# A change to a kernel

A Trainium2 kernel in raw Bass. Each change is traced through the code before it is run; then its result is given, and at the end why.

## The inputs

The reference program's inputs, by name, type and shape:

~~~text
x: float32 [2, 2048, 512]
ctx_1024: float32 [2, 77, 512]
mask_BxS2_if1: int32 [2, 77]
L0_attn_W_q: float32 [512, 512]
L0_attn_W_k: float32 [512, 512]
L0_attn_W_v: float32 [512, 512]
L0_xattn_Wq: float32 [512, 512]
L0_xattn_Wk: float32 [512, 512]
L0_xattn_Wv: float32 [512, 512]
L0_xattn_Wo: float32 [512, 512]
L0_ffn_w1: float32 [2048, 512]
L0_ffn_b1: float32 [2048]
L0_ffn_w2: float32 [512, 2048]
L0_ffn_b2: float32 [512]
L1_attn_W_q: float32 [512, 512]
L1_attn_W_k: float32 [512, 512]
L1_attn_W_v: float32 [512, 512]
L1_attn_W_o: float32 [512, 512]
L1_attn_beta_param: float32 [16]
L1_xattn_w_sim: float32 [1536]
L1_xattn_b_sim: float32 [1]
L1_xattn_W_qv: float32 [2048, 512]
L1_xattn_b_qv: float32 [512]
L1_ffn_ln_scale: float32 [512]
L1_ffn_ln_bias: float32 [512]
L1_ffn_attn_w: float32 [512, 512]
L1_ffn_attn_b: float32 [512]
L1_ffn_gate_w: float32 [8, 512]
L1_ffn_w1: float32 [8, 512, 2048]
L1_ffn_b1: float32 [8, 2048]
L1_ffn_w2: float32 [8, 2048, 512]
L1_ffn_b2: float32 [8, 512]
L1_ffn_next_w: float32 [512, 512]
L1_ffn_next_b: float32 [512]
~~~

## The kernel

This version passes the check below. Parts that the changes do not touch are left out, as marked.

~~~python
from contextlib import ExitStack
import concourse.bass as bass
from concourse import mybir
F32 = mybir.dt.float32
BF16 = mybir.dt.bfloat16
I32 = mybir.dt.int32
ALU = mybir.AluOpType
ACT = mybir.ActivationFunctionType
AX_X = mybir.AxisListType.X
P = 128
B = 2
S = 2048
# ... lines 13 to 15 left out
N_TILES = B * TB
LN_EPS = 1e-5
def run_stages(eng, stages, n=N_TILES):
    top = max(lag for lag, _ in stages)
    head = top + 2
    def once(i):
        for lag, stage in stages:
            if 0 <= i - lag < n:
                stage((i - lag) // 2, (i - lag) % 2)
    for i in range(head):
        once(i)
    pairs = (n - head) // 2
    if pairs:
        with eng.Fori(0, pairs) as k:
            for u in (0, 1):
                for lag, stage in stages:
                    c = head + u - lag
                    stage(k + c // 2, c % 2)
    for i in range(head + 2 * pairs, n + top):
        once(i)
def reached(eng, sem, h, p, k=1, per=1):
    eng.wait_ge(sem, h * (2 * per) + (p * per + k))
def freed(eng, sem, h, p, k=1, per=1, back=2, n=N_TILES):
    if isinstance(h, int):
        t = min(2 * h + p - back, n - 1)
        if t >= 0:
            eng.wait_ge(sem, t * per + k)
        return
    eng.wait_ge(sem, h * (2 * per) + ((p - back) * per + k))
# ... lines 45 to 66 left out
def l0_attention(nc, d, x, q_hat, gf, ident, ones, minus_half, consts):
    with ExitStack() as ctx:
# ... lines 69 to 95 left out
        mv_ready = ph.sem("mv_ready")
# ... lines 97 to 113 left out
        def _(sp):
# ... lines 115 to 118 left out
            run_stages(sp, [(0, load)])
# ... lines 120 to 122 left out
        def _(pool):
            nc.gpsimd.memset(acc[:], 0.0).then_inc(acc_zero, 1)
            def layernorm_scale(h, p):
                reached(pool, mv_ready, h, p)
# ... lines 127 to 146 left out
            run_stages(pool, [(0, layernorm_scale), (2, norms), (2, add_kv)])
        @block.vector
        def _(dve):
            def normalise(h, p):
# ... lines 151 to 154 left out
                nc.vector.bn_aggr(mv[:, p, :], stats[:, p, :]).then_inc(mv_ready, 1)
# ... lines 156 to 167 left out
            def low_x(h, p):
# ... lines 169 to 177 left out
            run_stages(dve, [(1, low_x), (0, normalise), (0, low_weights), (2, products)])
# ... lines 179 to 182 left out
        def _(act):
# ... lines 184 to 188 left out
            def high_x(h, p):
# ... lines 190 to 203 left out
            run_stages(act, [(1, high_x), (2, square_sums)])
        @block.tensor
        def _(pe):
# ... lines 207 to 212 left out
            def project(h, p):
# ... lines 214 to 225 left out
            run_stages(pe, [(1, transposes), (2, project)])
# ... lines 227 to 236 left out
def l0_cross_attention(nc, d, x, q_hat, gf, ffn_raw, ffn_in, ident, minus_half, eps, consts):
    with ExitStack() as ctx:
# ... lines 239 to 327 left out
        names = ("moved_ready x_moved stats_done mv_ready var_ready rstd_ready xn_ready xnT_psum xnT_ready qT_psum "
                 "qT_ready scores biased top_ready shifted exp_ready total_ready inv_ready probs_ready pT_psum pT_ready "
                 "attnT_psum attnT_ready y_psum x_added").split()
        (moved_ready, x_moved, stats_done, mv_ready, var_ready, rstd_ready, xn_ready, xnT_psum, xnT_ready, qT_psum,
# ... lines 332 to 341 left out
        def _(pool):
# ... lines 343 to 345 left out
            def layernorm_scale(h, p):
                reached(pool, mv_ready, h, p)
# ... lines 348 to 352 left out
            run_stages(pool, [(0, move), (0, layernorm_scale)])
        @block.vector
        def _(dve):
            def statistics(h, p):
# ... lines 357 to 364 left out
                nc.vector.bn_aggr(mv[:, p, :], stats[:, p, :]).then_inc(mv_ready, 1)
            def normalise(h, p):
# ... lines 367 to 398 left out
            run_stages(dve, [(3, divide), (0, statistics), (2, shift), (4, residual), (0, normalise)])
        @block.scalar
        def _(act):
# ... lines 402 to 422 left out
            run_stages(act, [(2, keep_qT), (1, keep_xnT), (3, keep_pT), (3, keep_attnT), (2, exponentials)])
        @block.tensor
        def _(pe):
# ... lines 426 to 478 left out
            run_stages(pe, [(2, queries), (4, out_projection), (2, score), (1, turn_xn), (3, attend)])
# ... lines 480 to 482 left out
def l0_ffn(nc, d, x, store, raw, raw_in, attn_raw, attn_in, ident, ones, minus_half, eps, consts):
    with ExitStack() as ctx:
# ... lines 485 to 563 left out
        names = ("stats_done mv_ready rs_own rx_ready xn_ready top_ready ax_own kx_ready rounded qx_ready qxT_psum "
                 "qxT_ready b2_added h_psum h_biased gelu_done square_done hsquare_own rh_ready toph_ready ah_own "
                 "kh_ready h_rounded qh_ready qhT_psum qhT_ready y_psum x_added made").split()
        (stats_done, mv_ready, rs_own, rx_ready, xn_ready, top_ready, ax_own, kx_ready, rounded, qx_ready, qxT_psum,
# ... lines 568 to 575 left out
        def _(pool):
# ... lines 577 to 580 left out
            def x_roots(h, p):
                v = mv[:, p, 1:2]
                r = [rs[:, p, n:n + 1] for n in range(6)]
                reached(pool, mv_ready, h, p)
# ... lines 585 to 608 left out
            run_stages(pool, [(3, round_h), (0, x_roots), (2, h_root), (2, add_b2)])
        @block.vector
        def _(dve):
            def statistics(h, p):
# ... lines 613 to 616 left out
                nc.vector.bn_aggr(mv[:, p, :], stats[:, p, :]).then_inc(mv_ready, 1)
            def normalise(h, p):
# ... lines 619 to 672 left out
            run_stages(dve, [(1, normalise), (3, scale_h), (2, bias), (0, statistics), (1, quantise), (2, top_h), (4, residual)])
        @block.scalar
        def _(act):
# ... lines 676 to 698 left out
            run_stages(act, [(3, scale_h), (2, gelu), (1, integers_of_x), (2, square), (1, keep_qxT), (3, keep_qhT)])
        @block.tensor
        def _(pe):
            def turn_x(h, p):
# ... lines 703 to 730 left out
            run_stages(pe, [(2, up), (4, down), (1, turn_x), (3, turn_h)])
# ... lines 732 to 748 left out
def l1_attention(nc, d, x, store, raw, raw_in, ident, minus_half, eps, consts):
    with ExitStack() as ctx:
# ... lines 751 to 781 left out
        update = ph.sb("update", [P, 2, DC, CW])
# ... lines 783 to 825 left out
        names = ("stats_done mv_ready var_ready rstd_ready xn_ready xnT_psum xh_ready xl_ready q_psum q_expo q_relu "
# ... lines 827 to 830 left out
        (stats_done, mv_ready, var_ready, rstd_ready, xn_ready, xnT_psum, xh_ready, xl_ready, q_psum, q_expo, q_relu,
# ... lines 832 to 840 left out
        def _(pool):
            def layernorm_scale(h, p):
                reached(pool, mv_ready, h, p)
# ... lines 844 to 852 left out
            run_stages(pool, [(3, remember(0)), (0, layernorm_scale), (3, remember(1))])
        @block.vector
        def _(dve):
            def statistics(h, p):
# ... lines 857 to 860 left out
                nc.vector.bn_aggr(mv[:, p, :], stats[:, p, :]).then_inc(mv_ready, 1)
            def normalise(h, p):
# ... lines 863 to 872 left out
            def low_a(h, p):
# ... lines 874 to 959 left out
            run_stages(dve, [(3, read_memory(0)), (5, low_a), (3, mask_update(0)), (1, low_xn), (4, shift),
                             (3, read_memory(1)), (2, sigma_q), (5, residual), (0, statistics), (3, mask_update(1)),
                             (2, sigma_k), (0, normalise), (4, combine)])
        @block.scalar
        def _(act):
# ... lines 965 to 970 left out
            def high_a(h, p):
# ... lines 972 to 1012 left out
            run_stages(act, [(3, keep_sk), (5, high_a), (2, keep_q), (1, high_xn), (2, keep_k), (4, exponentials),
                             (4, keep_pT), (2, keep_v)])
        @block.tensor
        def _(pe):
            def turn_a(h, p):
# ... lines 1018 to 1125 left out
            run_stages(pe, [(3, turn_sk), (3, read_memory(0)), (5, turn_a), (2, queries), (3, sum_update(0)),
# ... lines 1127 to 1129 left out
def l1_cross_attention(nc, d, x, raw, raw_in, ident, ones, minus_half, eps, consts):
    with ExitStack() as ctx:
# ... lines 1132 to 1203 left out
        def run(near, far):
            with ExitStack() as ctx3:
                q = Phase(nc, ctx3, f"x1{near}{far}")
                names = ("stats_done mv_ready var_ready rstd_ready xc_ready xnT_psum xh_ready xl_ready sim_psum sim_ready "
                         "top_ready exp_ready inv_ready probs_ready pT_psum pT_ready xf_ready hq_psum z_ready zh_ready "
                         "zl_ready b_added y_psum x_added xn_kept").split()
                (stats_done, mv_ready, var_ready, rstd_ready, xc_ready, xnT_psum, xh_ready, xl_ready, sim_psum, sim_ready,
# ... lines 1211 to 1228 left out
                def stages(eng, order):
                    behind = 3 if near is not None and far is not None else 0
                    run_stages(eng, [(lag + (behind if side == NEAR else 0), stage) for side, lag, stage in order
# ... lines 1232 to 1240 left out
                def _(pool):
                    def layernorm_scale(h, p):
                        reached(pool, mv_ready, h, p)
# ... lines 1244 to 1256 left out
                def _(dve):
                    def statistics(h, p):
# ... lines 1259 to 1262 left out
                        nc.vector.bn_aggr(mv[:, p, :], stats[:, p, :]).then_inc(mv_ready, 1)
                    def normalise(h, p):
# ... lines 1265 to 1302 left out
                    stages(dve, [(NEAR, 0, statistics), (NEAR, 1, low_xn), (FAR, 0, divide), (NEAR, 0, normalise),
# ... lines 1304 to 1329 left out
                def _(pe):
# ... lines 1331 to 1355 left out
                    def project(h, p):
# ... lines 1357 to 1367 left out
                    stages(pe, [(NEAR, 1, turn_xn), (FAR, 3, project), (FAR, 2, context_means), (FAR, 1, turn_probs),
# ... lines 1369 to 1478 left out
            for r in range(RING):
                unit(e, k * RING + r, r)
        for f in range(FC - RING * last, FC):
            unit(e, f, f % RING)
    expert(0, False)
    expert(1, False)
    with eng.Fori(2, E - 1) as e:
        expert(e, False)
    expert(E - 1, True)
def at_least(eng, sem, value):
    if not (isinstance(value, int) and value <= 0):
        eng.wait_ge(sem, value)
def l1_ffn(nc, d, x, out, proj_raw, proj_in, ident, minus_half, eps, consts):
    flat = "p c t -> p (c t)"
    with ExitStack() as ctx:
        ph = Phase(nc, ctx, "f1")
        xah = ph.sb("xah", [P, DC, TB, B, P], BF16)
        xal = ph.sb("xal", [P, DC, TB, B, P], BF16)
        proj_h = ph.sb("proj_h", [P, 2, DC, D], BF16)
        proj_l = ph.sb("proj_l", [P, 2, DC, D], BF16)
        INNER, LAST = range(2)
        b1 = ph.sb("b1", [P, E, FC])
        b2 = ph.sb("b2", [P, E, DC])
        last_bias = ph.sb("last_bias", [P, D])
        raw = proj_raw[:].rearrange("p w c n -> p (w c n)").rearrange("p (r n) -> p r n", r=RING)
        raw_in = [ph.sem(f"raw_in{r}") for r in range(RING)]
        v_in = ph.sem("v_in")
        split_loaded(nc, ph, proj_raw, proj_in, proj_h, proj_l)
        with ExitStack() as ctx2:
            q = Phase(nc, ctx2, "f1a")
            ln_scale = q.sb("ln_scale", [P, D])
            ln_bias = q.sb("ln_bias", [P, D])
            attn_bias = q.sb("attn_bias", [1, D])
            bias_h = q.sb("bias_h", [1, D], BF16)
            bias_l = q.sb("bias_l", [1, D], BF16)
            ones_row = q.sb("ones_row", [1, P], BF16)
            stats = q.sb("stats", [P, 2, 6])
            mv = q.sb("mv", [P, 2, 2])
            rs = q.sb("rs", [P, 2, 6])
            xL = q.sb("xL", [P, 2, D])
            xL_copy = q.sb("xL_copy", [P, 2, D])
            xs = q.sb("xs", [P, 2, D])
            xh = q.sb("xh", [P, 2, DC, P], BF16)
            xl = q.sb("xl", [P, 2, DC, P], BF16)
            xa = q.sb("xa", [P, 2, D])
            ps = q.banks()
            psT, psA = (lambda p: ps[:, p]), (lambda p: ps[:, 2 + p])
            psY = lambda p: ps[:, 4 + p]
            q_in = q.sem("q_in")
            names = ("stats_done mv_ready rs_own xL_ready xs_scaled xs_ready xL_kept xT_psum xh_ready xl_ready y_psum "
                     "bias_made xa_ready aT_psum ah_ready al_ready").split()
            (stats_done, mv_ready, rs_own, xL_ready, xs_scaled, xs_ready, xL_kept, xT_psum, xh_ready, xl_ready, y_psum,
             bias_made, xa_ready, aT_psum, ah_ready, al_ready) = (q.sem(n) for n in names)
            block = ctx2.enter_context(nc.Block())
            @block.sync
            def _(sp):
                sp.dma_start(ln_scale[:], d["ln_scale"]).then_inc(q_in, 16)
                sp.dma_start(ln_bias[:], d["ln_bias"]).then_inc(q_in, 16)
                sp.dma_start(attn_bias[:], d["b_f1a"][0:1]).then_inc(q_in, 16)
                sp.dma_start(b1[:], d["b_f1_1"]).then_inc(v_in, 16)
                sp.dma_start(b2[:], d["b_f1_2"]).then_inc(v_in, 16)
                sp.dma_start(last_bias[:], d["b_f1n"]).then_inc(v_in, 16)
                for r in range(RING):
                    sp.dma_start(raw[:, r], d["w_f1"][r]).then_inc(raw_in[r], 16)
            @block.gpsimd
            def _(pool):
                tt = nc.gpsimd.tensor_tensor
                pool.wait_ge(q_in, 48)
                def roots(h, p):
                    v = mv[:, p, 1:2]
                    r = [rs[:, p, n:n + 1] for n in range(6)]
                    reached(pool, mv_ready, h, p)
                    freed(pool, xs_scaled, h, p)
                    steps = [(r[0], v, eps[:], ALU.add), (r[1], r[0], minus_half[:, 0:1], ALU.pow), (r[2], v, r[1], ALU.mult),
                             (r[3], r[2], r[1], ALU.mult), (r[4], r[3], eps[:], ALU.add),
                             (r[5], r[4], minus_half[:, 0:1], ALU.pow)]
                    for n, (to, a, b, op) in enumerate(steps):
                        if n:
                            reached(pool, rs_own, h, p, n, 6)
                        tt(to, a, b, op).then_inc(rs_own, 1)
# ... lines 1559 to 1565 stand in the diff
                dve.wait_ge(q_in, 48)
                nc.vector.tensor_copy(bias_h[:], attn_bias[:]).then_inc(bias_made, 1)
                dve.wait_ge(bias_made, 2)
                nc.vector.tensor_tensor(bias_l[:], attn_bias[:], bias_h[:], ALU.subtract).then_inc(bias_made, 1)
                def statistics(h, p):
# ... lines 1571 to 1579 stand in the diff
                                            ALU.subtract, ALU.mult).then_inc(xL_ready, 1)
                    reached(dve, xL_ready, h, p)
                    reached(dve, rs_own, h, p, 6, 6)
                    freed(dve, xT_psum, h, p)
                    nc.vector.scalar_tensor_tensor(out=xs[:, p], in0=xL[:, p], scalar=rs[:, p, 5:6], in1=ln_scale[:],
                                                   op0=ALU.mult, op1=ALU.mult).then_inc(xs_scaled, 1)
                def low_x(h, p):
                    reached(dve, xh_ready, h, p)
                    freed(dve, y_psum, h, p)
                    nc.vector.tensor_tensor(xl[:, p].rearrange(flat), psT(p), xh[:, p].rearrange(flat),
                                            ALU.subtract).then_inc(xl_ready, 1)
                def add_xL(h, p):
                    reached(dve, y_psum, h, p)
                    reached(dve, xL_kept, h, p)
                    freed(dve, aT_psum, h, p)
                    nc.vector.tensor_tensor(xa[:, p], psY(p), xL_copy[:, p], ALU.add).then_inc(xa_ready, 1)
                def low_a(h, p):
# ... lines 1597 to 1603 stand in the diff
                    reached(act, xT_psum, h, p)
                    freed(act, y_psum, h, p)
                    nc.scalar.copy(xh[:, p].rearrange(flat), psT(p)).then_inc(xh_ready, 1)
                def keep_xL(h, p):
                    reached(act, xL_ready, h, p)
                    freed(act, xa_ready, h, p)
                    nc.scalar.copy(xL_copy[:, p], xL[:, p]).then_inc(xL_kept, 1)
# ... lines 1611 to 1617 stand in the diff
                    for c in range(DC):
                        mm = nc.tensor.transpose(bank[:, c * P:(c + 1) * P], tile[:, c * P:(c + 1) * P], ident[:])
                    return mm
                def turn_x(h, p):
                    reached(pe, xs_ready, h, p)
                    freed(pe, xl_ready, h, p)
                    turn(psT(p), xs[:, p]).then_inc(xT_psum, 1)
                def turn_a(h, p):
                    reached(pe, xa_ready, h, p)
                    freed(pe, al_ready, h, p)
                    turn(psA(p), xa[:, p]).then_inc(aT_psum, 1)
                def project(h, p):
                    reached(pe, xl_ready, h, p)
                    freed(pe, xa_ready, h, p)
                    for n, half in enumerate((bias_h, bias_l)):
                        nc.tensor.matmul(psY(p), ones_row[:], half[:], start=n == 0, stop=False)
                    for n, (s, w) in enumerate([(xh, proj_h), (xl, proj_h), (xh, proj_l)]):
                        for c in range(DC):
                            mm = nc.tensor.matmul(psY(p), s[:, p, c], w[:, INNER, c], start=False,
# ... lines 1637 to 1643 stand in the diff
        hh = ph.sb("hh", [P, 2, D], BF16)
        hl = ph.sb("hl", [P, 2, D], BF16)
        eh = ph.sb("eh", [P, DC, D], BF16)
        el = ph.sb("el", [P, DC, D], BF16)
        last = ph.sb("last", [P, 2, D])
        ps = ph.banks()
        psU, psE, psN = (lambda u: ps[:, u % 2]), (lambda j: ps[:, 2 + j]), (lambda n: ps[:, 6 + n % 2])
        (wh_ready, wl_ready, h_psum, gelu_done, hh_ready, hl_ready, used, eh_ready, el_ready, n_psum,
         biased, last_ready, x_added, stored) = (
            ph.sem(n) for n in ("wh_ready wl_ready h_psum gelu_done hh_ready hl_ready used eh_ready el_ready "
                                "n_psum biased last_ready x_added stored").split())
        block = ctx.enter_context(nc.Block())
        def before_last(f):
            return not isinstance(f, int) or f + 2 < FC
        @block.sync
        def _(sp):
            with sp.Fori(1, UNITS // RING) as k:
                for r in range(RING):
                    sp.wait_ge(wl_ready, k * RING + (r + 1 - RING))
                    sp.dma_start(raw[:, r], d["w_f1"][k * RING + r]).then_inc(raw_in[r], 16)
            def store(e):
                for n in range(4):
                    sp.wait_ge(x_added, e * 4 + (n + 1))
                    h = e * TE + n // 2
                    sp.dma_start(out[n % 2, h], x[:, n % 2, h, :]).then_inc(stored, 16)
            with sp.Fori(0, E) as e:
                store(e)
            sp.wait_ge(stored, N_TILES * 16)
        @block.scalar
        def _(act):
            act.wait_ge(v_in, 48)
            def high_weights(g, r):
                act.wait_ge(raw_in[r], (g - r) * (16 // RING) + 16)
                at_least(act, used, g - RING + 1)
                nc.scalar.copy(wh[:, r].rearrange("p w c t -> p (w c t)"), raw[:, r]).then_inc(wh_ready, 1)
            def result(e):
                act.wait_ge(used, (e + 1) * FC)
                at_least(act, n_psum, e * 4)
                for j in range(DC):
                    nc.scalar.activation(eh[:, j], psE(j), ACT.Identity, bias=b2[:, e, j:j + 1]).then_inc(eh_ready, 1)
            def last_gelu(e, n):
                act.wait_ge(biased, e * 4 + (n + 1))
                nc.scalar.activation(last[:, n % 2], last[:, n % 2], ACT.Gelu).then_inc(last_ready, 1)
            def unit(e, f, r):
                g = e * FC + f
                final = isinstance(e, int) and e == E - 1
                if not final or before_last(f):
                    high_weights(g + 2, (r + 2) % RING)
                act.wait_ge(h_psum, g + 1)
                at_least(act, hl_ready, g - 1)
                nc.scalar.activation(hid[:, r % 2], psU(r), ACT.Gelu, bias=b1[:, e, f:f + 1] if isinstance(f, int) else
                                     b1[:, e, bass.ds(f, 1)]).then_inc(gelu_done, 1)
                act.wait_ge(gelu_done, g + 1)
                at_least(act, used, g - 1)
                nc.scalar.copy(hh[:, r % 2], hid[:, r % 2]).then_inc(hh_ready, 1)
                if isinstance(f, int) and not (isinstance(e, int) and e == 0):
                    if f == 0:
                        result(e - 1)
                    if f in LAST_AT:
                        for n in LAST_AT[f]:
                            last_gelu(e - 1, n)
            high_weights(0, 0)
            high_weights(1, 1)
            run_experts(act, unit)
            result(E - 1)
            for n in range(4):
                last_gelu(E - 1, n)
        @block.vector
        def _(dve):
            dve.wait_ge(v_in, 48)
            def low_weights(g, r):
                dve.wait_ge(wh_ready, g + 1)
                nc.vector.tensor_tensor(wl[:, r].rearrange("p w c t -> p (w c t)"), raw[:, r],
                                        wh[:, r].rearrange("p w c t -> p (w c t)"), ALU.subtract).then_inc(wl_ready, 1)
            def result(e):
                for j in range(DC):
                    dve.wait_ge(eh_ready, e * 4 + (j + 1))
                    nc.vector.scalar_tensor_tensor(out=el[:, j], in0=psE(j), scalar=b2[:, e, j:j + 1], in1=eh[:, j],
                                                   op0=ALU.add, op1=ALU.subtract).then_inc(el_ready, 1)
            def last_bias_add(e, n):
# ... lines 1724 to 1945 left out
~~~

## The check

Each version is built for the chip and then run in the instruction-level simulator with its race detector on. The run must end, and the outputs must be finite and agree with the reference within bounds. A version can fail by a data race, a semaphore race, a deadlock, NaN or inf, wrong values, a read of memory that it has not written, or a refusal by the build. The simulator fills memory that was never written with NaN and refuses most reads of bytes that still belong to an earlier tile.

## Change 1, to the kernel above

~~~diff
--- before.py
+++ after.py
@@ -1559,7 +1559,7 @@
                 def bias_of_norm(h, p):
                     reached(pool, xs_scaled, h, p)
                     tt(xs[:, p], xs[:, p], ln_bias[:], ALU.add).then_inc(xs_ready, 1)
-                run_stages(pool, [(0, roots), (1, bias_of_norm)])
+                run_stages(pool, [(1, roots), (2, bias_of_norm)])
             @block.vector
             def _(dve):
                 nc.vector.memset(ones_row[:], 1.0).then_inc(bias_made, 1)
@@ -1571,9 +1571,11 @@
                     nc.vector.bn_stats(stats[:, p, :], x[:, p, h, :]).then_inc(stats_done, 1)
                     reached(dve, stats_done, h, p)
                     freed(dve, rs_own, h, p, 3, 6)
+                    freed(dve, xL_ready, h, p)
                     carry_wait(nc, dve, consts)
                     nc.vector.bn_aggr(mv[:, p, :], stats[:, p, :]).then_inc(mv_ready, 1)
                 def normalise(h, p):
+                    reached(dve, mv_ready, h, p)
                     reached(dve, rs_own, h, p, 2, 6)
                     freed(dve, xL_kept, h, p)
                     nc.vector.tensor_scalar(xL[:, p, :], x[:, p, h, :], mv[:, p, 0:1], rs[:, p, 1:2],
@@ -1597,7 +1599,7 @@
                     reached(dve, ah_ready, h, p)
                     nc.vector.tensor_tensor(xal[:, :, h, p], psA(p).rearrange("p (c t) -> p c t", c=DC), xah[:, :, h, p],
                                             ALU.subtract).then_inc(al_ready, 1)
-                run_stages(dve, [(0, statistics), (1, normalise), (5, low_a), (2, low_x), (3, add_xL)])
+                run_stages(dve, [(2, normalise), (0, statistics), (6, low_a), (3, low_x), (4, add_xL)])
             @block.scalar
             def _(act):
                 def high_x(h, p):
@@ -1611,7 +1613,7 @@
                 def high_a(h, p):
                     reached(act, aT_psum, h, p)
                     nc.scalar.copy(xah[:, :, h, p], psA(p).rearrange("p (c t) -> p c t", c=DC)).then_inc(ah_ready, 1)
-                run_stages(act, [(2, high_x), (1, keep_xL), (4, high_a)])
+                run_stages(act, [(3, high_x), (2, keep_xL), (5, high_a)])
             @block.tensor
             def _(pe):
                 def turn(bank, tile):
@@ -1637,7 +1639,7 @@
                                                   stop=n == 2 and c == DC - 1)
                     mm.then_inc(y_psum, 1)
                 pe.wait_ge(bias_made, 3)
-                run_stages(pe, [(2, turn_x), (3, project), (4, turn_a)])
+                run_stages(pe, [(3, turn_x), (4, project), (5, turn_a)])
         wh = ph.sb("wh", [P, RING, 2, DC, P], BF16)
         wl = ph.sb("wl", [P, RING, 2, DC, P], BF16)
         hid = ph.sb("hid", [P, 2, D])
~~~

### Trace

1. Hunks in order.
   - Pool: `roots` lag 0→1, `bias_of_norm` 1→2 (mv, rs, xs; mv_ready, rs_own, xs_scaled, xs_ready).
   - `statistics`: adds `freed(dve, xL_ready, h, p)` before `bn_aggr` writes mv.
   - `normalise`: adds `reached(dve, mv_ready, h, p)`.
   - DVE list: normalise lag 2 and first, statistics 0, low_a 6, low_x 3, add_xL 4.
   - ACT: 3, 2, 5 in place of 2, 1, 4.
   - PE: 3, 4, 5 in place of 2, 3, 4.
   - No buffer, bank, shape or operand changes.

2. Relative order per queue. Pool still issues roots(t), then bias_of_norm(t-1). ACT and PE shift every stage by one, so their sequences stay the same. On DVE, normalise(j), low_a(j-4), low_x(j-1), add_xL(j-2) keep their spacing. Only statistics moves: formerly add_xL(j-2), statistics(j+2), normalise(j+1); now normalise(j), statistics(j+2), low_a(j-4). It passes three stages.

3. Does the loop split still cover every tile? The DVE top is 6, head 8. `store(e)` walks four tiles for each e, and the final wait is `N_TILES * 16`; the line defining TB is left out. Taking S/P = 16 gives N_TILES 32, pairs 12, loop indices 8 to 31, tail 32 to 37. The smallest loop c is 8-6=2, so `freed` with back=2 yields at k=0, h=1, p=0 the value 2-2+1=1, correct. Pool: head 4, 14 pairs, tail 32 to 33. ACT and PE: head 7, 12 pairs, tail 31 to 36. Each stage sees 0 to 31 once.

4. Is mv two slots deep enough now that statistics runs two tiles ahead? Trip 0: statistics(0) writes mv[0]. Trip 1: statistics(1) writes mv[1]. Trip 2: normalise(0) reads mv[:,0,0:1] and increments xL_ready to 1; then statistics(2) waits `freed(dve, xL_ready...)`, t=0, value 1, before overwriting mv[0]. Pool's reads of v are steps 0 and 2 of roots(0); `freed(dve, rs_own, h, p, 3, 6)` asks for 3, after step 2. Both readers are covered. Middle trip 10: normalise(8) makes xL_ready 9, statistics(10) waits 8-based value 9. Last, tile 31: waits xL_ready 30 and rs_own 29*6+3=177. These match tile 29.

5. Could those waits deadlock? statistics(t) needs normalise(t-2)'s first instruction, which stands ahead of it in the same trip. normalise(t-2) needs rs_own 6(t-2)+6, from roots(t-2), which needs mv_ready t-1 (issued two trips earlier) and xs_scaled for t-4, also earlier. Had statistics come before normalise in the list, the wait would stick; the list puts `(2, normalise)` first. The `freed(xT_psum)` in normalise(t-2) needs turn_x(t-4), whose chain uses project and low_x from earlier trips exactly as before. The three passed stages produce nothing that statistics or roots needs.

6. Is stats[p] safe? bn_stats(t) overwrites what bn_aggr(t-2) read, with no direct wait in front. normalise(t-2), just ahead on DVE, waits mv_ready t-1, which is bn_aggr(t-2)'s completion. The new `reached` closes it directly, and the RAW mv→tensor_scalar on DVE too. The Trainium skill's Vector page warns that the pipeline drain does not secure a same-engine read after write; here a semaphore does.

7. rs, xL, xs: roots(t) rewrites rs[p] after xs_scaled t-1, following both DVE readers. xL[p] is rewritten after xL_kept(t-2); the DVE reader of t-2 finished before roots(t) started, which normalise(t) awaits through rs_own. xs[p] is rewritten after xT_psum(t-2). None of these lines depended on where statistics stood.

8. Did any reader lean on statistics' former late position? mv_ready is awaited in this block only by Pool and now DVE. Pool touches mv, rs, xs, never xl, xa or the banks, so nothing lost cover there. PSUM accesses keep their waits: low_x on xh_ready, high_x on xT_psum, turn_x on xl_ready.

9. Semaphore values: mv_ready has one incrementing queue, each `bn_aggr`. DVE's wait for t+1 may find t+2, since statistics(t+1) has been issued; the target increment is still tile t's, because bn_aggr(t+1) follows on the strict FIFO queue. xL_ready's new wait repeats one already passed by normalise. `carry_wait` has its body left out; it still sits between the waits and bn_aggr.

10. Weighing: no fault found. The riskiest access is bn_aggr(t) overwriting mv[p] after normalise(t-2) reads it; `freed(dve, xL_ready, h, p)` closes it, and the order in the DVE list keeps it live. A pass is forecast.

Verdict before the run: it passes the check (chance of passing: 94 in 100).

### Result

The version passed the check.

## Why change 1 passed

A near version failed with a data race:

~~~text
RaceCondition: Single-core race (core 0)
READ(f1a_mv) without proper synchronization with prior op WRITE(f1a_mv) which is DVE instruction #3024, but this READ is only synchronized with DVE instructions through #3022.
Prior Instruction I-11302 : DVE BNStatsAggregate out=[dt.float32@f1a_mv_set:[[4, 128], [1, 2]]] in=[dt.float32@f1a_stats_set:[[12, 128], [1, 6]]]  update:S[f1a_mv_ready]++1
[cut]
~~~

From that version to this one:

~~~diff
--- before.py
+++ after.py
@@ -1572,7 +1572,9 @@
                     reached(dve, stats_done, h, p)
                     freed(dve, rs_own, h, p, 3, 6)
+                    freed(dve, xL_ready, h, p)
                     carry_wait(nc, dve, consts)
                     nc.vector.bn_aggr(mv[:, p, :], stats[:, p, :]).then_inc(mv_ready, 1)
                 def normalise(h, p):
+                    reached(dve, mv_ready, h, p)
                     reached(dve, rs_own, h, p, 2, 6)
                     freed(dve, xL_kept, h, p)
@@ -1598,5 +1600,5 @@
                     nc.vector.tensor_tensor(xal[:, :, h, p], psA(p).rearrange("p (c t) -> p c t", c=DC), xah[:, :, h, p],
                                             ALU.subtract).then_inc(al_ready, 1)
-                run_stages(dve, [(0, statistics), (2, normalise), (6, low_a), (3, low_x), (4, add_xL)])
+                run_stages(dve, [(2, normalise), (0, statistics), (6, low_a), (3, low_x), (4, add_xL)])
             @block.scalar
             def _(act):
~~~

The weak place is `mv[:, p, :]`, which has two slots while statistics now runs two tiles ahead of normalise. Tiles t and t-2 share a slot, so `bn_aggr` of tile t must follow the `tensor_scalar` of tile t-2, which reads `mv[:, p, 0:1]`.

The list `[(2, normalise), (0, statistics), ...]` keeps that order. Normalise also waits `reached(dve, xL_ready, h, p)` after that read, so the read is complete before statistics starts.

The near version listed `(0, statistics), (2, normalise)`. Its only guard on this overwrite was `freed(dve, rs_own, h, p, 3, 6)`, which covers Pool's two reads of the variance but not the DVE read. `bn_aggr` of t then came first, and normalise of t-2 read the new tile's mean with nothing awaiting that write. The message names the `BNStatsAggregate` write #3024, with the read synchronised only through #3022. The reader is likely this `tensor_scalar`, since Pool's reads have their waits.

The rule comes from the code (slot reuse at distance two) and from the Trainium skill's Vector page: the drain does not secure a read after write on the same engine. The two added waits repeat orders that already follow from normalise's own xL_ready wait and from rs_own through Pool. The reordering is what removes the overwrite. The new order without those waits was not run.

On a chip. No chip run of this version is shown, and a pass in the simulator leaves that open.

The trace in hindsight. The forecast was right. Step 4 decided it: it matched the overwrite of mv against both readers, and its values recount (xL_ready 1 for tile 2, 9 for tile 10, 30 for tile 31; rs_own 177). Step 5 added that the list order keeps the new wait live, and step 9 rightly noted that the xL_ready wait repeats one normalise has passed. 

Step 3 took TB from a left-out line, and step 9 left the body of `carry_wait` open. The result settles in the checker that neither causes a failure, and that mv_ready running one past the awaited value is no semaphore race there.

To carry over. When a producer stage is moved to run as many tiles ahead as its buffer has slots, check that in each trip the last reader of the old tile stands before the producer and is awaited, including readers on the producer's own engine.
